# Block-major scratch layout for the layer-0 product, and row-tiled output-gate matmuls across two PSUM banks

A Trainium2 kernel in raw Bass, reviewed for correctness before it was run.

## The reference

~~~python
import numpy as np
import jax
import jax.numpy as jnp
def _softmax(x, axis=-1):
    return jax.nn.softmax(x, axis=axis)
def _gelu(x):
    return jax.nn.gelu(x, approximate=True)
def _silu(x):
    return jax.nn.silu(x)
def _sigmoid(x):
    return jax.nn.sigmoid(x)
def _layernorm(x, axis=-1, eps=1e-05):
    m = jnp.mean(x, axis=axis, keepdims=True)
    v = jnp.var(x, axis=axis, keepdims=True)
    return (x - m) / jnp.sqrt(v + eps)
def _scatter_add(tgt, idx, src, axis=0):
    return tgt.at[idx].add(src)
def _segment_sum(src, seg, n):
    return jax.ops.segment_sum(src, seg, n)
kernel_name = 'mk_conv_preact_d2_conv_nhwc128_r2_2c2d84'
def setup_inputs(seed: int=0):
    np.random.seed(seed)
    _w = jnp.asarray
    def _rec_inputs():
        import jax
        import jax.numpy as jnp
        _gk = jax.random.key(seed)
        x = -0.000125 + 0.9999 * jax.random.normal(jax.random.fold_in(_gk, 1), (1, 256, 256, 64), jnp.float32)
        return x
    x = _rec_inputs()
    def _L0_conv_setup():
        import jax, jax.numpy as jnp
        import numpy as np
        EPS = 1e-05
        def _ln(x, w, b):
            mu = jnp.mean(x, axis=-1, keepdims=True)
            var = jnp.var(x, axis=-1, keepdims=True)
            return (x - mu) * jax.lax.rsqrt(var + EPS) * w + b
        key = jax.random.key(seed)
        ks = jax.random.split(key, 10)
        B, N, C_Z, C_H = (1, 256, 64, 64)
        s = 0.02
        return {'z': jax.random.normal(ks[0], (B, N, N, C_Z), dtype=jnp.float32), 'mask': jnp.ones((B, N, N), dtype=jnp.float32), 'ln_in_w': jnp.ones((C_Z,), jnp.float32), 'ln_in_b': jnp.zeros((C_Z,), jnp.float32), 'w_ap': jax.random.normal(ks[1], (C_Z, C_H), jnp.float32) * s, 'b_ap': jnp.zeros((C_H,), jnp.float32), 'w_ag': jax.random.normal(ks[2], (C_Z, C_H), jnp.float32) * s, 'b_ag': jnp.ones((C_H,), jnp.float32), 'w_bp': jax.random.normal(ks[3], (C_Z, C_H), jnp.float32) * s, 'b_bp': jnp.zeros((C_H,), jnp.float32), 'w_bg': jax.random.normal(ks[4], (C_Z, C_H), jnp.float32) * s, 'b_bg': jnp.ones((C_H,), jnp.float32), 'w_g': jax.random.normal(ks[5], (C_Z, C_Z), jnp.float32) * s, 'b_g': jnp.ones((C_Z,), jnp.float32), 'w_z': jax.random.normal(ks[6], (C_H, C_Z), jnp.float32) * s, 'b_z': jnp.zeros((C_Z,), jnp.float32), 'ln_out_w': jnp.ones((C_H,), jnp.float32), 'ln_out_b': jnp.zeros((C_H,), jnp.float32)}
    _L0_conv_all = _L0_conv_setup()
    _L0_conv_in = {k: v for k, v in _L0_conv_all.items() if k in ('mask', 'ln_in_w', 'ln_in_b', 'w_ap', 'b_ap', 'w_ag', 'b_ag', 'w_bp', 'b_bp', 'w_bg', 'b_bg', 'w_g', 'b_g', 'w_z', 'b_z', 'ln_out_w', 'ln_out_b')}
    del _L0_conv_all
    def _L1_conv_setup():
        import jax, jax.numpy as jnp
        import numpy as np
        EPS = 1e-05
        AXIS = 1
        def _sparse_norm(x, alpha, beta):
            m = jnp.mean(x)
            v = jnp.var(x)
            nv = jax.lax.stop_gradient((x - m) * jax.lax.rsqrt(v + EPS))
            return alpha * nv + beta
        def _lin(x, W, b):
            return jnp.einsum('bijc,oc->bijo', x, W) + b
        key = jax.random.key(seed)
        ks = jax.random.split(key, 8)
        L, Cin, Cd = (256, 64, 64)
        g = 1.0 / np.sqrt(2.0)
        std_proj = g * np.sqrt(2.0 / (Cin + Cd))
        std_gate = np.sqrt(2.0 / (Cin + Cd))
        def w(k, o, i, s):
            return (jax.random.normal(k, (o, i), jnp.float32) * s).astype(jnp.float32)
        return {'z': jax.random.normal(ks[0], (1, L, L, Cin), jnp.float32), 'alpha_in': jnp.ones((1,), jnp.float32), 'beta_in': jnp.zeros((1,), jnp.float32), 'W_la': w(ks[1], Cd, Cin, std_proj), 'b_la': jnp.zeros((Cd,), jnp.float32), 'W_ga': w(ks[2], Cd, Cin, std_gate), 'b_ga': jnp.zeros((Cd,), jnp.float32), 'W_lb': w(ks[3], Cd, Cin, std_proj), 'b_lb': jnp.zeros((Cd,), jnp.float32), 'W_gb': w(ks[4], Cd, Cin, std_gate), 'b_gb': jnp.zeros((Cd,), jnp.float32), 'alpha_o': jnp.ones((1,), jnp.float32), 'beta_o': jnp.zeros((1,), jnp.float32), 'W_go': w(ks[5], Cin, Cin, std_gate), 'b_go': jnp.zeros((Cin,), jnp.float32), 'W_lo': w(ks[6], Cin, Cd, std_proj), 'b_lo': jnp.zeros((Cin,), jnp.float32)}
    _L1_conv_all = _L1_conv_setup()
    _L1_conv_in = {k: v for k, v in _L1_conv_all.items() if k in ('alpha_in', 'beta_in', 'W_la', 'b_la', 'W_ga', 'b_ga', 'W_lb', 'b_lb', 'W_gb', 'b_gb', 'alpha_o', 'beta_o', 'W_go', 'b_go', 'W_lo', 'b_lo')}
    del _L1_conv_all
    return {'x': x, 'L0_conv_mask': _L0_conv_in['mask'], 'L0_conv_ln_in_w': _L0_conv_in['ln_in_w'], 'L0_conv_ln_in_b': _L0_conv_in['ln_in_b'], 'L0_conv_w_ap': _L0_conv_in['w_ap'], 'L0_conv_b_ap': _L0_conv_in['b_ap'], 'L0_conv_w_ag': _L0_conv_in['w_ag'], 'L0_conv_b_ag': _L0_conv_in['b_ag'], 'L0_conv_w_bp': _L0_conv_in['w_bp'], 'L0_conv_b_bp': _L0_conv_in['b_bp'], 'L0_conv_w_bg': _L0_conv_in['w_bg'], 'L0_conv_b_bg': _L0_conv_in['b_bg'], 'L0_conv_w_g': _L0_conv_in['w_g'], 'L0_conv_b_g': _L0_conv_in['b_g'], 'L0_conv_w_z': _L0_conv_in['w_z'], 'L0_conv_b_z': _L0_conv_in['b_z'], 'L0_conv_ln_out_w': _L0_conv_in['ln_out_w'], 'L0_conv_ln_out_b': _L0_conv_in['ln_out_b'], 'L1_conv_alpha_in': _L1_conv_in['alpha_in'], 'L1_conv_beta_in': _L1_conv_in['beta_in'], 'L1_conv_W_la': _L1_conv_in['W_la'], 'L1_conv_b_la': _L1_conv_in['b_la'], 'L1_conv_W_ga': _L1_conv_in['W_ga'], 'L1_conv_b_ga': _L1_conv_in['b_ga'], 'L1_conv_W_lb': _L1_conv_in['W_lb'], 'L1_conv_b_lb': _L1_conv_in['b_lb'], 'L1_conv_W_gb': _L1_conv_in['W_gb'], 'L1_conv_b_gb': _L1_conv_in['b_gb'], 'L1_conv_alpha_o': _L1_conv_in['alpha_o'], 'L1_conv_beta_o': _L1_conv_in['beta_o'], 'L1_conv_W_go': _L1_conv_in['W_go'], 'L1_conv_b_go': _L1_conv_in['b_go'], 'L1_conv_W_lo': _L1_conv_in['W_lo'], 'L1_conv_b_lo': _L1_conv_in['b_lo']}
def reference(x, L0_conv_mask, L0_conv_ln_in_w, L0_conv_ln_in_b, L0_conv_w_ap, L0_conv_b_ap, L0_conv_w_ag, L0_conv_b_ag, L0_conv_w_bp, L0_conv_b_bp, L0_conv_w_bg, L0_conv_b_bg, L0_conv_w_g, L0_conv_b_g, L0_conv_w_z, L0_conv_b_z, L0_conv_ln_out_w, L0_conv_ln_out_b, L1_conv_alpha_in, L1_conv_beta_in, L1_conv_W_la, L1_conv_b_la, L1_conv_W_ga, L1_conv_b_ga, L1_conv_W_lb, L1_conv_b_lb, L1_conv_W_gb, L1_conv_b_gb, L1_conv_alpha_o, L1_conv_beta_o, L1_conv_W_go, L1_conv_b_go, L1_conv_W_lo, L1_conv_b_lo):
    import jax
    import jax.numpy as jnp
    def _L0_conv_ref(z, mask, ln_in_w, ln_in_b, w_ap, b_ap, w_ag, b_ag, w_bp, b_bp, w_bg, b_bg, w_g, b_g, w_z, b_z, ln_out_w, ln_out_b):
        import jax, jax.numpy as jnp
        import numpy as np
        EPS = 1e-05
        def _ln(x, w, b):
            mu = jnp.mean(x, axis=-1, keepdims=True)
            var = jnp.var(x, axis=-1, keepdims=True)
            return (x - mu) * jax.lax.rsqrt(var + EPS) * w + b
        m = mask[..., None]
        zn = _ln(z, ln_in_w, ln_in_b)
        a = m * jax.nn.sigmoid(zn @ w_ag + b_ag) * (zn @ w_ap + b_ap)
        b = m * jax.nn.sigmoid(zn @ w_bg + b_bg) * (zn @ w_bp + b_bp)
        p = jnp.einsum('bikc,bjkc->bijc', a, b)
        x = _ln(p, ln_out_w, ln_out_b) @ w_z + b_z
        g = jax.nn.sigmoid(zn @ w_g + b_g)
        return x * g
    def _L1_conv_ref(z, alpha_in, beta_in, W_la, b_la, W_ga, b_ga, W_lb, b_lb, W_gb, b_gb, alpha_o, beta_o, W_go, b_go, W_lo, b_lo):
        import jax, jax.numpy as jnp
        import numpy as np
        EPS = 1e-05
        AXIS = 1
        def _sparse_norm(x, alpha, beta):
            m = jnp.mean(x)
            v = jnp.var(x)
            nv = jax.lax.stop_gradient((x - m) * jax.lax.rsqrt(v + EPS))
            return alpha * nv + beta
        def _lin(x, W, b):
            return jnp.einsum('bijc,oc->bijo', x, W) + b
        zn = _sparse_norm(z, alpha_in, beta_in)
        a = jax.nn.sigmoid(_lin(zn, W_ga, b_ga)) * _lin(zn, W_la, b_la)
        b = jax.nn.sigmoid(_lin(zn, W_gb, b_gb)) * _lin(zn, W_lb, b_lb)
        if AXIS == 1:
            k = jnp.einsum('bitc,bjtc->bijc', a, b)
        else:
            k = jnp.einsum('btic,btjc->bijc', a, b)
        kn = _sparse_norm(k, alpha_o, beta_o)
        return jax.nn.sigmoid(_lin(zn, W_go, b_go)) * _lin(kn, W_lo, b_lo)
    def _gn(v, G=32, eps=1e-05):
        B_, H_, W_, C_ = v.shape
        g = v.reshape(B_, H_, W_, G, C_ // G)
        m = jnp.mean(g, axis=(1, 2, 4), keepdims=True)
        s = jnp.var(g, axis=(1, 2, 4), keepdims=True)
        return ((g - m) / jnp.sqrt(s + eps)).reshape(v.shape)
    def _ln_c(v, eps=1e-06):
        m = jnp.mean(v, axis=-1, keepdims=True)
        s = jnp.var(v, axis=-1, keepdims=True)
        return (v - m) / jnp.sqrt(s + eps)
    def _ln_t(v, eps=1e-05):
        m = jnp.mean(v, axis=-1, keepdims=True)
        s = jnp.var(v, axis=-1, keepdims=True)
        return (v - m) / jnp.sqrt(s + eps)
    def _to_tokens(v):
        B_, H_, W_, C_ = v.shape
        return v.reshape(B_, H_ * W_, C_)
    def _from_tokens(t, like):
        return t.reshape(like.shape)
    x = x + _L0_conv_ref(_gn(x), L0_conv_mask, L0_conv_ln_in_w, L0_conv_ln_in_b, L0_conv_w_ap, L0_conv_b_ap, L0_conv_w_ag, L0_conv_b_ag, L0_conv_w_bp, L0_conv_b_bp, L0_conv_w_bg, L0_conv_b_bg, L0_conv_w_g, L0_conv_b_g, L0_conv_w_z, L0_conv_b_z, L0_conv_ln_out_w, L0_conv_ln_out_b)
    x = x + _L1_conv_ref(_gn(x), L1_conv_alpha_in, L1_conv_beta_in, L1_conv_W_la, L1_conv_b_la, L1_conv_W_ga, L1_conv_b_ga, L1_conv_W_lb, L1_conv_b_lb, L1_conv_W_gb, L1_conv_b_gb, L1_conv_alpha_o, L1_conv_beta_o, L1_conv_W_go, L1_conv_b_go, L1_conv_W_lo, L1_conv_b_lo)
    return x
_drawn_inputs = setup_inputs
def setup_inputs(seed=0):
    import zlib
    import numpy as np
    out = dict(_drawn_inputs(seed))
    spreads = {'L0_conv_ln_in_w': (1.0, 0.6),
     'L0_conv_ln_in_b': (0.0, 0.1),
     'L0_conv_b_ap': (0.0, 0.1),
     'L0_conv_b_ag': (1.0, 0.6),
     'L0_conv_b_bp': (0.0, 0.1),
     'L0_conv_b_bg': (1.0, 0.6),
     'L0_conv_b_g': (1.0, 0.6),
     'L0_conv_b_z': (0.0, 0.1),
     'L0_conv_ln_out_w': (1.0, 0.2),
     'L0_conv_ln_out_b': (0.0, 0.461),
     'L1_conv_b_la': (0.0, 0.1),
     'L1_conv_b_ga': (0.0, 0.671),
     'L1_conv_b_lb': (0.0, 0.1),
     'L1_conv_b_gb': (0.0, 0.54),
     'L1_conv_b_go': (0.0, 0.436),
     'L1_conv_b_lo': (0.0, 0.1)}
    factors = {'L0_conv_w_ag': 29.796, 'L0_conv_w_bg': 26.196, 'L0_conv_w_g': 8.0}
    for name, (base, spread) in spreads.items():
        noise = np.random.default_rng([zlib.crc32(name.encode()), seed]).standard_normal(out[name].shape)
        drawn = base * np.exp(spread * noise) if base else spread * noise
        out[name] = jnp.asarray(drawn.astype(out[name].dtype))
    for name, factor in factors.items():
        out[name] = (out[name] * factor).astype(out[name].dtype)
    return out
~~~

## The kernel before

This version passed the check below.

Parts that the change does not touch are left out, as marked.

~~~python
import numpy as np
from contextlib import ExitStack
import concourse.bass as bass
from concourse import mybir
ROWS = 256
COLS = 256
CH = 64
P = 128
ROW = 2 * CH
GR = 4
NG = ROWS // GR
BANK = 512
CHUNK = 16
NQ = CH // CHUNK
LOAD_ROWS = 16
LOAD_SLOTS = 4
LG = LOAD_ROWS // GR
BR = 32
BG = BR // GR
NB = ROWS // BR
HR = 16
HG = HR // GR
HS = 4
AHEAD = 4
# ... lines 25 to 28 left out
ROUNDS = (10, 13, 14, 14, 13)
NT = len(ROUNDS)
FIRST = [sum(ROUNDS[:t]) for t in range(NT + 1)]
TG = max(ROUNDS)
TL = ROUNDS[-1]
CONST_ROW = 31
assert FIRST[NT] == NG and 2 * TG <= CONST_ROW
SUMS_LAG = 2
ROW_LAG = 4
SPREADS = [(FIRST[t + 1] + SUMS_LAG + ROW_LAG + u * ROUNDS[min(t + 1, NT - 1)] // ROUNDS[t], t, u)
           for t in range(NT) for u in range(ROUNDS[t])]
ROWS_AT = [sum(step <= FIRST[t + 1] + SUMS_LAG for step, _, _ in SPREADS) for t in range(NT)]
QW = 4 * CHUNK
PR = 2 * GR
NP = ROWS // PR
AP = 2
W_G = NQ * QW
W_Z = W_G + ROW
W_N = W_Z + ROW
E_G = NQ * 2 * QW
E_Z = E_G + ROW
E_N = E_Z + ROW
UB = 8
SPLIT_ROWS = ((0, 2, 4, 6), (0, 2, 3, 5, 7))
EPS = 1e-5
Z_SCALE = 2.0 ** 8
W_TOP = 2.0 ** 13
X1_TOP = 2.0 ** 9
W1_TOP = 2.0 ** -1
AB_TOP = 2.0 ** 14
assert CH * X1_TOP * W1_TOP == AB_TOP
BIAS_SHARE = W1_TOP / AB_TOP
C_ID, C_GM, C_ONES, C_E0, C_NE0, C_E1, C_E2, C_N = 0, 128, 256, 384, 385, 386, 387, 388
L_CM, L_DROP, L_SEL, L_EPS, L_ECOL, L_BSEL, L_N = 0, 128, 256, 320, 384, 512, 640
V_LNW, V_LNB, V_OW, V_OB, V_AI, V_BI, V_AO, V_BO, V_N = range(9)
def build(nc, x, mask, w0, w1, bias0, bias1, vecs, consts, norm_consts, spread, ones3, out):
    f32 = mybir.dt.float32
    bf16 = mybir.dt.bfloat16
    f16 = mybir.dt.float16
    i32 = mybir.dt.int32
    ALU = mybir.AluOpType
    ACT = mybir.ActivationFunctionType
    ds = bass.ds
    x_tok = x[0].rearrange("r (p q) c -> p r (q c)", q=2)
    x_runs = x[0].rearrange("(g r) (p w) c -> (r p) g (w c)", r=GR, w=2 * GR)
    out_runs = out[0].rearrange("(g r) (p w) c -> (r p) g (w c)", r=GR, w=2 * GR)
    p_dram = nc.dram_tensor("p_scratch", [P, CH // 2, 2 * ROWS * 2], f32, kind="Internal").ap()
    k_dram = nc.dram_tensor("k_scratch", [CH, ROWS, 2, P], f32, kind="Internal").ap()
    p_blocks = p_dram.rearrange("p c (q r e) -> p (c q) (r e)", q=2, e=2)
    ctx = ExitStack()
    with ctx:
        def sb(name, cols, dt=f32):
            return ctx.enter_context(nc.sbuf_tensor(name, [P, cols], dt))
        def sem(name):
            return ctx.enter_context(nc.semaphore(name))
        XT_ALL = sb("XT_ALL", NG * BANK)
        XT = XT_ALL[:, :].rearrange("p (r n) -> p r n", n=P)
        halves = XT_ALL[:, :].bitcast(f16)
        AB = sb("AB", 2 * 2 * CHUNK * ROWS)
        CF = sb("CF", C_N)
        RAW = sb("RAW", W_N)
        EFF = sb("EFF", E_N)
        BROW = sb("BROW", ROW, bf16)
        ONES3 = sb("ONES3", P, bf16)
        MS = sb("MS", 2 * BANK)
        S1 = sb("S1", BANK)
        WK = sb("WK", 8 * BANK)
        BIASR = sb("BIASR", W_G, bf16)
        REC = sb("REC", 6 * NG)
        rows_tmp = sb("rows_tmp", 2 * ROWS // 4)
        VEC = sb("VEC", V_N)
        T = sb("T", 36)
        table_tmp = sb("table_tmp", 12)
        PS = ctx.enter_context(nc.psum_tensor("PS", [P, 8, BANK], f32))
        w_hi, w_lo = (EFF[:, 0:E_Z].bitcast(f16)[:, i * E_Z:(i + 1) * E_Z] for i in range(2))
        def half(g, i):
            return halves[:, ds(g * (2 * BANK) + i * BANK, BANK)]
        def split_rows(layer, u):
            return u % UB in SPLIT_ROWS[layer]
# ... lines 108 to 125 left out
        NCF = part(L_N)
# ... lines 127 to 235 left out
        N_CONSTS = 6
# ... lines 237 to 246 left out
        LOWS_V = [u for u in range(TL) if u % 3 == 1]
# ... lines 248 to 251 left out
        def spread_banks(n):
            return PS[:, 4 + n % 2 * 2:6 + n % 2 * 2, 0:2 * P]
        def two(tile):
            return tile.rearrange("p (b n) -> p b n", b=2)
        MASKS_V = (1,)
        MASKS_P = 4 - len(MASKS_V)
# ... lines 258 to 263 left out
        HIGHS_V = (3,)
        HIGHS_A = 4 - len(HIGHS_V)
        def ab_rows(tile, n8, u):
            return tile[:, :, :, ds(n8 * (UB * PR) + u * PR, PR)]
        def mask_tile(eng, n4, u):
            rows = maskT[:, :, ds(n4 * (4 * PR) + u * PR, PR)]
            return eng.tensor_tensor(ab[:, :, :, ds(n4 * (4 * PR) + u * PR, PR)], sig[:, u],
                                     rows.unsqueeze(2).to_broadcast([P, 2, 2 * CHUNK, PR]), ALU.mult)
        def reached(eng, semaphore, value):
            if not isinstance(value, int) or value > 0:
                eng.wait_ge(semaphore, value)
        @block.sync
        def _(sp):
            def load_x(g, s):
                for h in range(2):
                    sp.dma_start(xg[:, s, h * LG // 2:(h + 1) * LG // 2, :],
                                 x_runs[:, ds(g + h * LG // 2, LG // 2), :]).then_inc(xs_in[s], 16)
            sp.dma_start(CF[:, :], consts).then_inc(ident_in, 16)
            load_x(0 * LG, 0)
# ... lines 283 to 286 left out
            load_x(3 * LG, 3)
            with sp.Fori(1, ROWS // LOAD_ROWS // LOAD_SLOTS) as t4:
                for s in range(LOAD_SLOTS):
                    g = sp.snap(t4 * (LOAD_SLOTS * LG) + s * LG)
                    sp.wait_ge(tr_done, t4 * (LG * LOAD_SLOTS) + LG * (s + 1 - LOAD_SLOTS))
                    load_x(g, s)
            for dst, src in ((NCF, norm_consts), (VEC[:, :], vecs), (RAW[:, :], w0),
                             (brow0[0:2, :], bias0), (spread_sb, spread), (ONES3[:, :], ones3)):
                sp.dma_start(dst, src).then_inc(consts_in, 16)
            for layer in range(2):
                if layer == 0:
                    sp.wait_ge(small_out, 4)
                    sp.dma_start(RAW[:, :], w1).then_inc(raw1_in, 16)
                def store_pair(q, pair):
                    sp.wait_ge(st_ready, q * CHUNK + (2 * pair + 2))
                    at_pair = q * (CHUNK // 2) + pair
                    if not isinstance(q, int):
                        at_pair = sp.snap(at_pair)
                    sp.dma_start(p_dram[:, ds(at_pair, 1), :],
                                 st[:, pair % 2].rearrange("p n e -> p (n e)").unsqueeze(1)
                                 ).then_inc(p_stored[pair % 2], 16)
                def store_k(q, c):
                    sp.wait_ge(st_ready, q * CHUNK + (c + 1 + CH))
                    at_c = q * CHUNK + c
                    if not isinstance(q, int):
                        at_c = sp.snap(at_c)
                    sp.dma_start(k_dram[ds(at_c, 1), :, :, :].rearrange("c (h m) q p -> m c h (q p)", h=2),
                                 st1[:, c % 4].rearrange("m (h n) -> m h n", h=2).unsqueeze(1)
                                 ).then_inc(k_stored[c % 4], 16)
                def load_p(row, s):
                    for h in range(4):
                        sp.dma_start(ptb[:, s, h * CH // 4:(h + 1) * CH // 4, :],
                                     p_blocks[:, h * CH // 4:(h + 1) * CH // 4, ds(row * 2, 2 * BR)]
                                     ).then_inc(p_in[s], 16)
                def load_rows(row, s):
                    for h in range(2):
                        sp.dma_start(xb[:, s, h * HR // 2:(h + 1) * HR // 2, :],
                                     x_tok[:, ds(row + h * HR // 2, HR // 2), :]).then_inc(xb_in[s], 16)
                if layer == 0:
                    with sp.Fori(0, NQ - 1) as q:
                        for pair in range(CHUNK // 2):
                            store_pair(q, pair)
                else:
                    with sp.Fori(0, NQ) as q:
                        for c in range(CHUNK):
                            store_k(q, c)
                    def load_k(b):
                        s = b % PS1
# ... lines 335 to 346 left out
                            load_k(b + PS1)
                        sp.wait_ge(ob_ready, (b + 1) * PG1)
                        sp.dma_start(out_runs[:, b * PG1:(b + 1) * PG1, :],
                                     ob[:, b % PS1].rearrange("p (g n) -> p g n", n=BANK)
                                     ).then_inc(ob_stored[b % PS1], 16)
                    for s in range(PS1):
                        sp.wait_ge(ob_stored[s], 16 * (NB1 // PS1))
                    break
                first_pieces = {0: (0, 16), 2: (16, 36), 4: (36, 56)}
                for pair in range(CHUNK // 2):
                    store_pair(NQ - 1, pair)
                    if pair in first_pieces:
                        lo, hi = first_pieces[pair]
                        stored = (CH - CHUNK + 2 * max((hi - CH + CHUNK) // 2, 0)) // 4
                        for s in range(2):
                            sp.wait_ge(p_stored[s], 16 * stored)
                        sp.wait_ge(ein_done, CH - CHUNK + hi // 8 + 1)
                        sp.dma_start(ptb[:, 0, lo:hi, :], p_blocks[:, lo:hi, 0:2 * BR]).then_inc(p_in[0], 16)
                for s in range(2):
                    sp.wait_ge(p_stored[s], 16 * (CH // 4))
                sp.dma_start(ptb[:, 0, 56:CH, :], p_blocks[:, 56:CH, 0:2 * BR]).then_inc(p_in[0], 16)
                load_rows(0, 0)
                load_rows(HR, 1)
                load_p(BR, 1)
                load_rows(2 * HR, 2)
                load_rows(3 * HR, 3)
                with sp.Fori(0, NB // 2 - 1) as b2:
                    for s in range(2):
                        for h in range(2):
                            slot = 2 * s + h
                            row = sp.snap(b2 * (2 * BR) + (slot * HR + HS * HR))
                            p_row = sp.snap(b2 * (2 * BR) + (s * BR + 2 * BR))
                            groups = sp.snap(b2 * (2 * BG) + ((slot + 1) * HG))
                            tiles = sp.snap(b2 * (2 * BG) + ((s + 1) * BG))
                            sp.wait_ge(x1tr_done, groups)
                            load_rows(row, slot)
                            if h == 0:
                                sp.wait_ge(tb_done, tiles)
                                load_p(p_row, s)
                sp.wait_ge(xadd_done, NG)
                sp.dma_start(brow1[0:2, :], bias1).then_inc(brow1_in, 16)
        @block.tensor
        def _(pe):
            def mm(dst, lhsT, rhs, start=True, stop=True):
                return nc.tensor.matmul(dst, lhsT, rhs, start=start, stop=stop)
            pe.wait_ge(ident_in, 16)
            def transpose_loads(t4):
                for s in range(LOAD_SLOTS):
                    for u in range(LG):
                        g = s * LG + u
                        if u == 0:
                            pe.wait_ge(xs_in[s], t4 * 32 + 32)
                        reached(pe, xt_ready, t4 * (LG * LOAD_SLOTS) + (g - 3))
                        for r in range(GR):
# ... lines 401 to 408 left out
            last.then_inc(mask_tr, 1)
            with pe.Fori(1, ROWS // LOAD_ROWS // LOAD_SLOTS) as t4:
                transpose_loads(t4)
            smalls = [0]
            def small(pairs):
                smalls[0] += 1
                pe.wait_ge(small_in, smalls[0])
                for args in pairs:
                    last = mm(*args)
                last.then_inc(small_out, 1)
            pe.wait_ge(mask_ready, 1)
# ... lines 420 to 480 left out
            for layer in range(2):
                free = sqp_ready if layer == 0 else st_ready
                def rows_times(bank, g, r, column):
                    dst = bank[:, r * ROW:(r + 1) * ROW]
                    hi, lo = (half(g, i)[:, r * P:(r + 1) * P] for i in range(2))
                    mm(dst, hi, w_hi[:, ds(column, ROW)], True, False)
                    mm(dst, hi, w_lo[:, ds(column, ROW)], False, False)
                    return mm(dst, lo, w_hi[:, ds(column, ROW)], False, True)
                def add_bias(q, n, first):
                    for t in range(2):
                        row = BIASR[t * CH:(t + 1) * CH, q * QW:(q + 1) * QW]
                        last = mm(PS[:, 2 * (n % 4) + t, :], ONES3[t * CH:(t + 1) * CH, :],
                                  row.unsqueeze(1).to_broadcast([CH, PR, QW]), first, not first)
                    return last
                def project(q, n, bias=True):
# ... lines 496 to 499 left out
                    else:
                        reached(pe, prod_done[layer], q * NP + (n - 3))
                    begun = layer == 1 and bias
                    if begun:
                        add_bias(q, n, True)
                    for r in range(PR):
                        g, at_r = 2 * n + r // GR, r % GR
                        hi, lo = (half(g, i)[:, at_r * P:(at_r + 1) * P] for i in range(2))
                        for i, (x, w) in enumerate(((hi, w_hi), (hi, w_lo), (lo, w_hi))):
                            if split_rows(layer, n):
                                ends = r == 0 and i == 0, r == PR - 1 and i == 2
                                for t in range(2):
                                    half_rows = slice(t * CH, (t + 1) * CH)
                                    last = mm(PS[:, 2 * s + t, r * QW:(r + 1) * QW], x[half_rows, :],
                                              w[half_rows, (2 * q + t) * QW:(2 * q + t + 1) * QW],
                                              ends[0] and not begun, ends[1] and (layer == 0 or begun))
                            else:
                                ends = at_r == 0 and i == 0, at_r == GR - 1 and i == 2
                                last = mm(PS[:, 2 * s + r // GR, at_r * ROW:(at_r + 1) * ROW], x,
                                          w[:, q * ROW:(q + 1) * ROW],
                                          ends[0] and not begun, ends[1] and (layer == 0 or begun))
                    if layer == 0 or begun:
                        last.then_inc(proj_done[layer], 1)
                def project_gate(g):
                    if layer == 0:
                        for r in range(GR):
                            last = rows_times(PS[:, g if g < AHEAD else g % 2, :], g, r, E_G)
                        last.then_inc(g_done, 1)
                    else:
                        bank, hi, lo = PS[:, g % 4, :], w_hi[:, E_G:E_Z], w_lo[:, E_G:E_Z]
                        mm(bank, hi, half(g, 0), True, False)
                        mm(bank, lo, half(g, 0), False, False)
                        mm(bank, hi, half(g, 1), False, True).then_inc(gate1_done, 1)
                def chunk(q):
                    for n in range(AP, NP):
                        project(q, n)
                    if q < NQ - 1:
                        for n in range(AP):
                            project(q + 1, n)
                    else:
                        for g in range(AHEAD):
                            pe.wait_ge(prod_done[layer], q * NP + (NP - 3 + g // 2))
                            project_gate(g)
# ... lines 543 to 549 left out
                    for c in range(CHUNK):
                        reached(pe, free, q * CHUNK + (max(c - 3, 0) + CH * layer))
                        for h in range(2):
                            dst = PS[:, 4 + c % 4, h * ROWS:(h + 1) * ROWS]
                            for kq in range(2):
                                if layer == 0:
                                    a, b = ab[:, kq, 2 * c, :], ab[:, kq, 2 * c + 1, :]
                                    last = mm(dst, b[:, h::2], a, kq == 0, kq == 1)
                                else:
                                    pairs = (ab_hi, ab_hi), (ab_hi, ab_lo), (ab_lo, ab_hi)
                                    for i, (a, b) in enumerate(pairs):
                                        last = mm(dst.rearrange("m (q p) -> m q p", q=2),
                                                  a[:, kq, 2 * c, h * P:(h + 1) * P],
                                                  b[:, kq, 2 * c + 1, :].rearrange("k (p q) -> k q p", q=2),
# ... lines 564 to 571 left out
                if layer == 0:
                    pe.wait_ge(lo_done, AHEAD)
                    pe.wait_ge(var_ready, NT + 1)
                for n in range(AP):
# ... lines 576 to 587 left out
                if layer == 1:
# ... lines 589 to 592 left out
                    for step in range(NG + 2):
                        g = step
                        if g < NG:
                            if g % PG1 == 0:
                                pe.wait_ge(kt_in[g // PG1 % PS1], 32 * (g // PG1 // PS1 + 1))
                            reached(pe, y1_done, g - 1)
                            mm(PS[:, 4 + g % 2, :], EFF[:, E_Z:E_N],
                               kt[:, g // PG1 % PS1, g % PG1 * BANK:(g % PG1 + 1) * BANK]).then_inc(z1_done, 1)
                        g = step + 2
                        if AHEAD <= g < NG:
                            pe.wait_ge(gate1_ready, g - 3)
                            project_gate(g)
# ... lines 605 to 610 left out
                                                           x1sum[:, g % 4, r:BANK:GR], ident)
                            last.then_inc(back_done, 1)
                    break
                w_out = EFF[:, E_Z:E_N]
                pe.wait_ge(free, CH)
                for step in range(NG + 3):
                    g = step
                    if g < NG:
                        pe.wait_ge(pn_done, g + 1)
                        pe.wait_ge(pn_done_p, g + 1)
                        reached(pe, pt_ready, g - 1)
                        for r in range(GR):
                            last = nc.tensor.transpose(PS[:, 4 + g % 2, r * P:(r + 1) * P], pn[:, g % 2, r, :], ident)
                        last.then_inc(tb_done, 1)
                    if AHEAD <= g < NG:
                        pe.wait_ge(sg_done, g - 1)
                        project_gate(g)
                    g = step - 1
                    if 0 <= g < NG:
                        pe.wait_ge(pt_ready, g + 1)
                        reached(pe, y_done, g - 1)
                        bank = PS[:, 6 + g % 2, :]
                        mm(bank, ONES3[:, :], BROW[:, :].unsqueeze(1).to_broadcast([P, GR, ROW]), True, False)
                        for r in range(GR):
                            last = mm(bank[:, r * P:(r + 1) * P], pt[:, g % 2, r * P:(r + 1) * P], w_out,
                                      False, r == GR - 1)
                        last.then_inc(z_done, 1)
                    g = step - 3
                    if 0 <= g < NG:
                        pe.wait_ge(xadd_done, g + 1)
                        if g < 2:
                            pe.wait_ge(sg_done, g + 3)
                        if g < NG - 2:
                            reached(pe, x1split_done, g - 1)
                        else:
                            pe.wait_ge(sg_done, NG)
                        for r in range(GR):
                            row = g * GR + r
                            last = nc.tensor.transpose(PS[:, new_x_bank(g), r * P:(r + 1) * P],
                                                       xb[:, row // HR % HS, row % HR, :], ident)
                        last.then_inc(x1tr_done, 1)
                pe.wait_ge(brow1_in, 16)
                pe.wait_ge(y_done, NG)
                pe.wait_ge(pt_ready, NG)
                mm(PS[:, 5, 0:W_G], ones[0:1, :], brow1[0:1, 0:W_G], True, False)
                mm(PS[:, 6, 2:3], brow1[0:2, W_Z:W_N], ones[0:2, 0:1])
                mm(PS[:, 6, 0:1], brow1[0:2, W_G:W_Z], ones[0:2, 0:1], True, False)
                small([(PS[:, 7, 0:1], group_mean, T[:, 0:1])])
                small([(PS[:, 7, 2:3], group_mean, T[:, 3:4])])
                small([(PS[:, 7, 4:6], ones, T[:, 10:12])])
        @block.scalar
        def _(act):
            def transposed(t4):
# ... lines 664 to 675 left out
            def load_table(function):
                nc.scalar.activation(table_tmp[:, tables[0]:tables[0] + 1], CF[:, C_ONES:C_ONES + 1], function)
                tables[0] += 1
            def root(n, dst, src, ahead=True):
                if ahead:
                    load_table(ACT.Sqrt)
# ... lines 682 to 707 left out
            for u in range(TL):
                n = NG - TL + u
                act.wait_ge(zn_done, n + 1)
                nc.scalar.activation(half(n, 0), zn[:, n % 8], ACT.Copy).then_inc(hi_done, 1)
            for layer in range(2):
                base = NQ * NG * layer
                def gates(q, n8, us):
                    for u in us:
                        n = q * NP + (n8 * UB + u)
                        act.wait_ge(proj_done[layer], n + 1)
                        if layer == 0:
                            tile = sig[:, u % 4]
                            reached(act, *masks_before(q * (NP // 4) + n8 * (UB // 4) - 1, u))
                        else:
                            tile = sig1[:, u]
                            reached(act, ablo_done, n - (UB - 1))
                            if u >= 4 and isinstance(n8, int):
                                reached(act, k_stored[u - 4], q * (16 * CHUNK // 4))
                                reached(act, acc_done, q * CHUNK + CH)
                        nc.scalar.activation(tile, unit(layer, u)[:, :, 0:2 * CHUNK, :],
                                             ACT.Sigmoid, scale=T[:, 22:23] if layer == 0 else T[:, 28:29]
                                             ).then_inc(sig_done, 1)
                        if layer == 1 and us != range(AP):
                            high(q, n8, u - 1)
                def high(q, n8, u):
# ... lines 733 to 735 left out
                def chunk(q, last=False):
# ... lines 737 to 740 left out
                    gates(q, 0, range(AP, UB))
                    with act.Fori(1, NP // UB) as n8:
                        gates(q, n8, range(UB))
                    if not last:
                        gates(q + 1, 0, range(AP))
                    for c in range(CHUNK):
                        s = (c // 2) % 2
                        act.wait_ge(ein_done, q * CHUNK + (c + 1 + CH * layer))
                        if layer == 1:
                            reached(act, k_stored[c % 4], q * (16 * CHUNK // 4) + 16 * (c // 4))
                            act.wait_ge(acc_done, q * CHUNK + (max(c - 3, 0) + CH))
                            nc.scalar.activation(st1[:, c % 4], PS[:, 4 + c % 4, :], ACT.Identity,
                                                 scale=T[:, 29:30]).then_inc(st_ready, 1)
                        else:
                            if c % 2 == 0:
                                reached(act, p_stored[s], q * (16 * CHUNK // 4) + 16 * (c // 4))
                                reached(act, acc_done, q * CHUNK + max(c - 2, 0))
                            nc.scalar.activation(st[:, s, :, c % 2], PS[:, 4 + c % 4, :], ACT.Copy
                                                 ).then_inc(st_ready, 1)
                            reached(act, acc_done, q * CHUNK + c)
                            nc.scalar.activation(sqp, PS[:, 4 + c % 4, :], ACT.Square).then_inc(sqp_ready, 1)
                gates(0, 0, range(AP))
                rounds(act, chunk, NQ, 1, lambda q: chunk(q, last=True))
                if layer == 1:
                    def gate1_steps(g0, ks, evictions):
                        for k in ks:
                            g = g0 + k
                            act.wait_ge(gate1_done, g + 1)
                            reached(act, o_done, g - 3)
                            nc.scalar.activation(gate1[:, k % 4], PS[:, k % 4, :], ACT.Sigmoid,
                                                 bias=T[:, 32:33], scale=T[:, 28:29]).then_inc(gate1_ready, 1)
                            if evictions:
                                evict(g - 4, k - 4)
                    def evict(g, k):
# ... lines 775 to 778 left out
                        nc.scalar.activation(ob[:, s, k % PG1 * BANK:(k % PG1 + 1) * BANK], PS[:, 6 + k % 2, :],
                                             ACT.Copy).then_inc(ob_ready, 1)
                    load_table(ACT.Sigmoid)
                    gate1_steps(0, range(AHEAD), False)
                    root(NT + 5, T[:, 5:6], T[:, 4:5])
                    load_table(ACT.Sigmoid)
                    gate1_steps(0, range(AHEAD, 16), True)
                    gate1_steps(16, range(16), True)
                    with act.Fori(2, NG // 16) as i:
                        gate1_steps(i * 16, range(16), True)
                    for k in range(AHEAD):
                        evict(NG - AHEAD + k, 16 - AHEAD + k)
                    break
                root(NT + 2, S1[:, :], sqp)
                load_table(ACT.Sigmoid)
                act.wait_ge(weights_ready, 1)
                for s in range(2):
                    act.wait_ge(p_stored[s], 16 * (CH // 4))
                def finish_steps(g0, n_steps, lo):
                    for k in range(n_steps):
                        g = g0 + k
                        if lo[0] <= k < lo[1]:
                            act.wait_ge(tb_done, g + 1)
                            reached(act, z_done, g - 1)
                            nc.scalar.activation(pt[:, k % 2], PS[:, 4 + k % 2, :], ACT.Copy).then_inc(pt_ready, 1)
                            ahead = isinstance(g, int) and g < AHEAD
                            act.wait_ge(g_done, g + 1)
                            reached(act, xadd_done, g - 3)
                            nc.scalar.activation(sg[k % 4], PS[:, k if ahead else k % 2, :], ACT.Sigmoid,
                                                 scale=T[:, 22:23]).then_inc(sg_done, 1)
                        if lo[2] <= k < lo[3]:
                            h = g - 4
                            act.wait_ge(x1tr_done, h + 1)
                            act.wait_ge(bn_done, h + (1 + NG))
                            bank = new_x_bank(h) if isinstance(h, int) else 2 + k % 2
                            nc.scalar.activation(half(h, 0), PS[:, bank, :], ACT.Identity, scale=T[:, 25:26]
                                                 ).then_inc(x1t_ready, 1)
                finish_steps(0, 16, (0, 16, 4, 16))
                with act.Fori(1, NG // 16) as i:
                    finish_steps(i * 16, 16, (0, 16, 0, 16))
                finish_steps(NG, 4, (0, 0, 0, 4))
                root(NT + 3, T[:, 5:6], T[:, 4:5])
                root(NT + 4, T[:, 17:18], T[:, 16:17], ahead=False)
                load_table(ACT.Sigmoid)
        @block.gpsimd
        def _(pool):
            def low(n):
                pool.wait_ge(hi_done, n + 1)
                nc.gpsimd.tensor_tensor(half(n, 1), zn[:, n % 8], half(n, 0), ALU.subtract).then_inc(lo_done, 1)
            for n in range(NG - TL):
                low(n)
# ... lines 830 to 838 left out
            pool.wait_ge(weights_ready, 1)
            def finish_steps(g0, n_steps, lo):
                for k in range(n_steps):
                    g = g0 + k
                    if lo[0] <= k < lo[1]:
                        s, u = (k // BG) % 2, k % BG
                        if u == 0:
                            pool.wait_ge(p_in[s], g0 * 4 + 64)
                        if k == 0:
                            reached(pool, rstd_ready, g0 // 16 if isinstance(g0, int) else quarter[0])
# ... lines 849 to 854 left out
                    if lo[2] <= k < lo[3]:
# ... lines 856 to 859 left out
                        rows = xb[:, slot, u * GR:(u + 1) * GR, :].rearrange("p r m -> p (r m)")
                        nc.gpsimd.tensor_tensor(rows, rows, sg[(k + 1) % 4], ALU.add).then_inc(xadd_done, 1)
            quarter = [0]
            finish_steps(0, 16, (0, 16, 3, 16))
# ... lines 864 to 882 left out
            def x1_sum(g, k):
                reached(pool, back_done, g - 3)
                nc.gpsimd.tensor_tensor(x1sum[:, k % 4], half(g, 0), half(g, 1), ALU.add).then_inc(x1sum_done, 1)
            for k in range(8):
                x1_sum(k, k)
# ... lines 888 to 891 left out
        def _(dve):
# ... lines 893 to 903 left out
            V = nc.vector
# ... lines 905 to 946 left out
            def split_weights(done):
# ... lines 948 to 959 left out
                for hi, lo, w in tiles[:-1]:
                    V.tensor_tensor(lo, w, hi, ALU.subtract).then_inc(dve_step, 1)
                steps[0] += len(tiles) - 1
                dve.wait_ge(dve_step, steps[0])
# ... lines 964 to 1023 left out
            def normalise(n):
# ... lines 1025 to 1036 left out
                if not last:
                    V.tensor_tensor(two(half(n, 0)), xt, spread_banks(n), ALU.mult).then_inc(hi_done, 1)
                elif u - 2 in LOWS_V:
                    low(u - 2)
            assert LOWS_V[-1] < TL - 2
            def low(u):
                n = NG - TL + u
                dve.wait_ge(hi_done, n + 1)
                V.tensor_tensor(half(n, 1), zn[:, n % 8], half(n, 0), ALU.subtract).then_inc(lo_done_v, 1)
            for n in range(NG):
                for t in range(NT):
# ... lines 1048 to 1058 left out
            for layer in range(2):
# ... lines 1060 to 1075 left out
                def chunk(q):
                    with dve.Fori(0, NP // UB) as n8:
                        products(q, n8)
                    for c in range(CHUNK):
                        s = (c // 2) % 2
                        dve.wait_ge(st_ready, q * CHUNK + (c + 1 + CH * layer))
                        if layer == 0:
                            reached(dve, acc_done, q * CHUNK + c)
                            V.tensor_tensor(S1[:, :], S1[:, :], st[:, s, :, c % 2], ALU.add).then_inc(s1_done, 1)
                            dve.wait_ge(sqp_ready, q * CHUNK + (c + 1))
                            dve.wait_ge(s1_done, q * CHUNK + (c + 1))
                            V.tensor_tensor(S2, S2, sqp, ALU.add).then_inc(acc_done, 1)
                        else:
                            V.bn_stats(REC[:, ds((q * CHUNK + c) * 6, 6)], st1[:, c % 4]).then_inc(acc_done, 1)
                if layer == 0:
                    dve.wait_ge(lo_done, low_count(TL - 1))
# ... lines 1092 to 1096 left out
                if layer == 0:
# ... lines 1098 to 1102 left out
                    def rstd_rows(i):
                        def rows(tile):
                            return tile.rearrange("p (q r) -> p q r", q=2)[:, :, i * ROWS // 4:(i + 1) * ROWS // 4]
                        r, w = rows(S1[:, :]), rows_tmp[:, :].rearrange("p (q r) -> p q r", q=2)
# ... lines 1107 to 1111 left out
                else:
# ... lines 1113 to 1138 left out
                    break
                def finish_steps(g0, n_steps, lo):
                    for k in range(n_steps):
                        g = g0 + k
                        if lo[0] <= k < lo[1]:
                            s, u = (k // BG) % 2, k % BG
                            if u == 0:
                                dve.wait_ge(p_in[s], g0 * 4 + 64)
                            reached(dve, tb_done, g - 1)
                            src = ptb[:, s].rearrange("p (c q) (r e) -> p q c r e", q=2, e=2)
# ... lines 1149 to 1155 left out
                        if lo[2] <= k < lo[3]:
                            h = g - 2
                            dve.wait_ge(z_done, h + 1)
                            dve.wait_ge(sg_done, h + 1)
                            tile = sg[(k + 2) % 4]
                            V.tensor_tensor(tile, PS[:, 6 + k % 2, :], tile, ALU.mult).then_inc(y_done, 1)
                        split(k, g, lo)
                        if lo[4] <= k < lo[5]:
                            h = g - 4
                            dve.wait_ge(x1tr_done, h + 1)
                            bank = new_x_bank(h) if isinstance(h, int) else 2 + k % 2
                            V.bn_stats(REC[:, ds(h * 6, 6)], PS[:, bank, :]).then_inc(bn_done, 1)
                def split(k, g, lo):
                    if lo[6] <= k < lo[7]:
                        h = g - 5
# ... lines 1171 to 1249 left out
def kernel(**inputs):
# ... lines 1251 to 1289 left out
    args = [nc.dram_tensor(n, v.shape, mybir.dt.from_np(v.dtype), kind="ExternalInput").ap()
            for n, v in arrays.items()]
    out = nc.dram_tensor("out", (1, ROWS, COLS, CH), mybir.dt.float32, kind="ExternalOutput").ap()
# ... lines 1293 to 1296 left out
~~~

## The change

The layer-0 product scratch in DRAM becomes block-major, so that each 32-row block a partition reads back is contiguous. Each channel pair is stored by two DMAs, one per pixel of the pair, and `load_p` moves 4 KiB runs instead of 256-byte pieces. The layer-0 output gate from group `AHEAD` on contracts only the 64 partitions of each pixel. The two halves run as separate row tiles into banks 0 and 1, and one sigmoid gathers both banks into the usual row layout.

~~~diff
--- before.py
+++ after.py
@@ -71,11 +71,11 @@
     ds = bass.ds
     x_tok = x[0].rearrange("r (p q) c -> p r (q c)", q=2)
     x_runs = x[0].rearrange("(g r) (p w) c -> (r p) g (w c)", r=GR, w=2 * GR)
     out_runs = out[0].rearrange("(g r) (p w) c -> (r p) g (w c)", r=GR, w=2 * GR)
-    p_dram = nc.dram_tensor("p_scratch", [P, CH // 2, 2 * ROWS * 2], f32, kind="Internal").ap()
+    p_dram = nc.dram_tensor("p_scratch", [P, NB, CH // 2, 2, 2 * BR], f32, kind="Internal").ap()
     k_dram = nc.dram_tensor("k_scratch", [CH, ROWS, 2, P], f32, kind="Internal").ap()
-    p_blocks = p_dram.rearrange("p c (q r e) -> p (c q) (r e)", q=2, e=2)
+    p_blocks = p_dram.rearrange("p b c q n -> p b (c q) n")
     ctx = ExitStack()
     with ctx:
         def sb(name, cols, dt=f32):
             return ctx.enter_context(nc.sbuf_tensor(name, [P, cols], dt))
@@ -301,23 +301,25 @@
                     sp.wait_ge(st_ready, q * CHUNK + (2 * pair + 2))
                     at_pair = q * (CHUNK // 2) + pair
                     if not isinstance(q, int):
                         at_pair = sp.snap(at_pair)
-                    sp.dma_start(p_dram[:, ds(at_pair, 1), :],
-                                 st[:, pair % 2].rearrange("p n e -> p (n e)").unsqueeze(1)
-                                 ).then_inc(p_stored[pair % 2], 16)
+                    tile = st[:, pair % 2].rearrange("p n e -> p (n e)").rearrange("p (q b n) -> p q b n", q=2, b=NB)
+                    for q2 in range(2):
+                        sp.dma_start(p_dram[:, :, ds(at_pair, 1), q2, :], tile[:, q2].unsqueeze(2)
+                                     ).then_inc(p_stored[pair % 2], 16)
                 def store_k(q, c):
                     sp.wait_ge(st_ready, q * CHUNK + (c + 1 + CH))
                     at_c = q * CHUNK + c
                     if not isinstance(q, int):
                         at_c = sp.snap(at_c)
                     sp.dma_start(k_dram[ds(at_c, 1), :, :, :].rearrange("c (h m) q p -> m c h (q p)", h=2),
                                  st1[:, c % 4].rearrange("m (h n) -> m h n", h=2).unsqueeze(1)
                                  ).then_inc(k_stored[c % 4], 16)
-                def load_p(row, s):
+                def load_p(block, s):
                     for h in range(4):
-                        sp.dma_start(ptb[:, s, h * CH // 4:(h + 1) * CH // 4, :],
-                                     p_blocks[:, h * CH // 4:(h + 1) * CH // 4, ds(row * 2, 2 * BR)]
+                        piece = slice(h * CH // 4, (h + 1) * CH // 4)
+                        sp.dma_start(ptb[:, s, piece, :].rearrange("p c n -> p (c n)").unsqueeze(1),
+                                     p_blocks[:, ds(block, 1), piece, :].rearrange("p b c n -> p b (c n)")
                                      ).then_inc(p_in[s], 16)
                 def load_rows(row, s):
                     for h in range(2):
                         sp.dma_start(xb[:, s, h * HR // 2:(h + 1) * HR // 2, :],
@@ -358,32 +360,32 @@
                     if pair in first_pieces:
                         lo, hi = first_pieces[pair]
                         stored = (CH - CHUNK + 2 * max((hi - CH + CHUNK) // 2, 0)) // 4
                         for s in range(2):
-                            sp.wait_ge(p_stored[s], 16 * stored)
+                            sp.wait_ge(p_stored[s], 32 * stored)
                         sp.wait_ge(ein_done, CH - CHUNK + hi // 8 + 1)
-                        sp.dma_start(ptb[:, 0, lo:hi, :], p_blocks[:, lo:hi, 0:2 * BR]).then_inc(p_in[0], 16)
+                        sp.dma_start(ptb[:, 0, lo:hi, :], p_blocks[:, 0, lo:hi, :]).then_inc(p_in[0], 16)
                 for s in range(2):
-                    sp.wait_ge(p_stored[s], 16 * (CH // 4))
-                sp.dma_start(ptb[:, 0, 56:CH, :], p_blocks[:, 56:CH, 0:2 * BR]).then_inc(p_in[0], 16)
+                    sp.wait_ge(p_stored[s], 32 * (CH // 4))
+                sp.dma_start(ptb[:, 0, 56:CH, :], p_blocks[:, 0, 56:CH, :]).then_inc(p_in[0], 16)
                 load_rows(0, 0)
                 load_rows(HR, 1)
-                load_p(BR, 1)
+                load_p(1, 1)
                 load_rows(2 * HR, 2)
                 load_rows(3 * HR, 3)
                 with sp.Fori(0, NB // 2 - 1) as b2:
                     for s in range(2):
                         for h in range(2):
                             slot = 2 * s + h
                             row = sp.snap(b2 * (2 * BR) + (slot * HR + HS * HR))
-                            p_row = sp.snap(b2 * (2 * BR) + (s * BR + 2 * BR))
+                            p_block = sp.snap(b2 * 2 + (s + 2))
                             groups = sp.snap(b2 * (2 * BG) + ((slot + 1) * HG))
                             tiles = sp.snap(b2 * (2 * BG) + ((s + 1) * BG))
                             sp.wait_ge(x1tr_done, groups)
                             load_rows(row, slot)
                             if h == 0:
                                 sp.wait_ge(tb_done, tiles)
-                                load_p(p_row, s)
+                                load_p(p_block, s)
                 sp.wait_ge(xadd_done, NG)
                 sp.dma_start(brow1[0:2, :], bias1).then_inc(brow1_in, 16)
         @block.tensor
         def _(pe):
@@ -520,11 +522,20 @@
                                           ends[0] and not begun, ends[1] and (layer == 0 or begun))
                     if layer == 0 or begun:
                         last.then_inc(proj_done[layer], 1)
                 def project_gate(g):
-                    if layer == 0:
+                    if layer == 0 and g < AHEAD:
                         for r in range(GR):
-                            last = rows_times(PS[:, g if g < AHEAD else g % 2, :], g, r, E_G)
+                            last = rows_times(PS[:, g, :], g, r, E_G)
+                        last.then_inc(g_done, 1)
+                    elif layer == 0:
+                        for r in range(GR):
+                            hi, lo = (half(g, i)[:, r * P:(r + 1) * P] for i in range(2))
+                            for i, (x, w) in enumerate(((hi, w_hi), (hi, w_lo), (lo, w_hi))):
+                                for q in range(2):
+                                    rows = slice(q * CH, (q + 1) * CH)
+                                    last = mm(PS[:, q, r * CH:(r + 1) * CH], x[rows, :],
+                                              w[rows, E_G + q * CH:E_G + (q + 1) * CH], i == 0, i == 2)
                         last.then_inc(g_done, 1)
                     else:
                         bank, hi, lo = PS[:, g % 4, :], w_hi[:, E_G:E_Z], w_lo[:, E_G:E_Z]
                         mm(bank, hi, half(g, 0), True, False)
@@ -622,9 +633,9 @@
                         for r in range(GR):
                             last = nc.tensor.transpose(PS[:, 4 + g % 2, r * P:(r + 1) * P], pn[:, g % 2, r, :], ident)
                         last.then_inc(tb_done, 1)
                     if AHEAD <= g < NG:
-                        pe.wait_ge(sg_done, g - 1)
+                        pe.wait_ge(sg_done, g)
                         project_gate(g)
                     g = step - 1
                     if 0 <= g < NG:
                         pe.wait_ge(pt_ready, g + 1)
@@ -752,9 +763,9 @@
                             nc.scalar.activation(st1[:, c % 4], PS[:, 4 + c % 4, :], ACT.Identity,
                                                  scale=T[:, 29:30]).then_inc(st_ready, 1)
                         else:
                             if c % 2 == 0:
-                                reached(act, p_stored[s], q * (16 * CHUNK // 4) + 16 * (c // 4))
+                                reached(act, p_stored[s], q * (32 * CHUNK // 4) + 32 * (c // 4))
                                 reached(act, acc_done, q * CHUNK + max(c - 2, 0))
                             nc.scalar.activation(st[:, s, :, c % 2], PS[:, 4 + c % 4, :], ACT.Copy
                                                  ).then_inc(st_ready, 1)
                             reached(act, acc_done, q * CHUNK + c)
@@ -792,9 +803,9 @@
                 root(NT + 2, S1[:, :], sqp)
                 load_table(ACT.Sigmoid)
                 act.wait_ge(weights_ready, 1)
                 for s in range(2):
-                    act.wait_ge(p_stored[s], 16 * (CH // 4))
+                    act.wait_ge(p_stored[s], 32 * (CH // 4))
                 def finish_steps(g0, n_steps, lo):
                     for k in range(n_steps):
                         g = g0 + k
                         if lo[0] <= k < lo[1]:
@@ -803,10 +814,15 @@
                             nc.scalar.activation(pt[:, k % 2], PS[:, 4 + k % 2, :], ACT.Copy).then_inc(pt_ready, 1)
                             ahead = isinstance(g, int) and g < AHEAD
                             act.wait_ge(g_done, g + 1)
                             reached(act, xadd_done, g - 3)
-                            nc.scalar.activation(sg[k % 4], PS[:, k if ahead else k % 2, :], ACT.Sigmoid,
-                                                 scale=T[:, 22:23]).then_inc(sg_done, 1)
+                            if ahead:
+                                nc.scalar.activation(sg[k % 4], PS[:, k, :], ACT.Sigmoid,
+                                                     scale=T[:, 22:23]).then_inc(sg_done, 1)
+                            else:
+                                nc.scalar.activation(sg[k % 4].rearrange("p (r q c) -> p r q c", r=GR, q=2),
+                                                     PS[:, 0:2, 0:GR * CH].rearrange("p q (r c) -> p r q c", r=GR),
+                                                     ACT.Sigmoid, scale=T[:, 22:23]).then_inc(sg_done, 1)
                         if lo[2] <= k < lo[3]:
                             h = g - 4
                             act.wait_ge(x1tr_done, h + 1)
                             act.wait_ge(bn_done, h + (1 + NG))
~~~

## The check

The check is the build for the chip, then a run in the instruction-level simulator with its race detector on. The run must end, and the outputs must be finite and agree with the reference within bounds. The ways it can end:

A. it passes
B. a data race: two accesses to the same memory (SBUF, PSUM or DRAM) that nothing orders, a PSUM bank conflict among them
C. a semaphore race: a wait that different increments can meet, or an increment or clear that is not ordered with a wait and can change what the wait sees
D. deadlock or hang: instructions wait on each other for ever, whether the build finds the cycle, the simulator stops, or the run times out
E. NaN or inf turns up in an output or on the way
F. wrong values: finite, but they differ from the reference by more than the check allows
G. a read of memory that was never written or still holds another tile's data, or an access out of bounds
H. the build refuses the kernel: no space, an operand or instruction that the hardware rules do not allow, or a check of the builder such as low-precision accumulation
I. the chip stops the program with an error

## The review, before the run

**Scratch layout.** An `st` slot is `(n e)` with n = h·256 + i, so 1024 elements split as q(2) × b(8) × 64.
- The store pairs `tile[:, q2].unsqueeze(2)`, [128,8,1,64], with `p_dram[:, :, ds(at_pair, 1), q2, :]`, also [128,8,1,64].
- In `p_blocks`, c has stride 128 and q stride 64, so `(c q)` merges. Index 2·pair+q and inner `(r e)` match the consumer's `"p (c q) (r e) -> p q c r e"`.
- `load_p` has [128,1,1024] on both sides. The block index 2·b2+s+2 is the old row divided by 32.
- All 8·32·2·64 elements per partition are written, so no NaN is read.

**`p_stored` counts.** Each slot gets 16 pairs × 2 DMAs × 16 = 512 = `32 * (CH // 4)`.
- One chunk adds 4·32 = 128 = `32 * CHUNK // 4` per slot, and `32 * (c // 4)` counts the earlier pairs of that slot.
- ScalarE waits for both halves before refilling a slot. The next stores follow its `st_ready`, so a later store cannot meet an earlier wait.
- The early pieces wait for 12, 12 and 14 stores per slot (384, 384, 448). At pair 4, slot 0 has 15 issued, but the fifteenth follows ScalarE's own wait for 448. Slot 1 has exactly 14.
- Piece 36:56 needs pairs up to 27, which is 14 per slot.
- Stores still in flight touch pairs 24 and above, at addresses disjoint from the early reads.
- `p_in[0]` still gets four increments of 16.

**Gate banks.** For g ≥ 4 each gate writes both banks 0 and 1, so the old wait of g−1 would be too weak. The new `pe.wait_ge(sg_done, g)` requires every earlier sigmoid to have finished.
- Gate 4 waits for 4, so the two-bank form cannot overwrite unread gates 0 and 1.
- New-x transposes use banks 2/3. The last two wait for `sg_done` = 64 before they can take a gate bank.

**Row tiles.** The PSUM page of the Trainium skill says different row tiles must not write one bank at once. Here q picks both the row tile and the bank, as in the existing `split_rows` path. Each (q, r) group stops before the next `start` in its bank. A later start clears bits and leaves data, as the old per-row groups already relied on.

**Deadlock from the tighter wait.** PE step g now needs ScalarE's sigmoid g−1.
- That needs `tb_done` g and `g_done` g, both from step g−1. It also needs `z_done` g−2, where step g−1 already gave g−1.
- It needs `xadd_done` g−4, whose `y_done` g−4 rests on z and sg of group g−5.
- ScalarE's preceding x1t is group g−6, transposed at PE step g−3. Its `bn_stats` needs nothing from PE step g. There is no cycle.

**Sigmoid shape.** Input and output are [128,4,2,64], three free dimensions, as many as the existing `sig` activations use. The output lands at r·128 + q·64 + c, where the z product and residual expect it. Groups 0 to 3 keep the one-bank form on both engines. Loop trips with a register g correctly take the two-bank form.

**Numerics.** Dropping the off-diagonal 64×64 blocks is exact only if the `E_G` weights, folded bias included, are block-diagonal. The old result was right for independent pixels, so the off-diagonal data terms vanish. A bias spread over all 128 rows would escape that argument. The two-row `brow` layout, with `L_BSEL`, and the projections' half-row contraction both point to a bias kept in its own half.

**Least trusted.** The folded gate bias in `EFF` comes first, as its construction is not shown. Next is any unseen wait on `p_stored` still counting 16 per pair. The visible consumers are covered: ScalarE waits for 512, and GpSimd and VectorE wait on `p_in`, whose last piece follows both full `p_stored` waits.

Chances: A 0.87, B 0.03, C 0.01, D 0.02, E 0.01, F 0.03, G 0.01, H 0.02, I 0.00.

Forecast: A

## The result

The version passed the check. It also gave the right result on a Trainium2 chip.

## Which parts matter

Each of these was run through the same check:

- the change without its part at lines 305 to 319 (from `sp.dma_start(p_dram[:, ds(at_pair, 1), :],`) of the kernel before: was refused by the build ("IndexError: For AP AP { tensor: Py(0x7f1c9702ec00), offset: Int(0), ap: BoxedI64Pairs([[32768, 128], [4096, 8], [128, 32], [64, 2], [1, 64]]), const_val: None, runtime_checks: RuntimeChecks(None), dep_tracking_offset: None }, index DynSlice(start=RuntimeValue(val=BinaryOp(left=RuntimeValue(val=RegisterHandles(handles=(RegisterHandle(name="SP_SP___fori_143_i_snap_146", engine=SP),)), min_val=0, max_val=2, guaranteed_mod_val=0, out_of_modulus=1), right=RuntimeValue(val=8, min_val=8, max_val=8, guaranteed_mod_val=0, out_of_modulus=8), op=mult), min_val=0, m")
- the change without its part at lines 796 to 808 (from `act.wait_ge(p_stored[s], 16 * (CH // 4))`) of the kernel before: gave wrong values ("output 0 (1, 256, 256, 64): relative error 6.516e-02 (under 2e-2 is asked for); farthest at (0, 87, 193, 34): -0.8693220019340515 for -0.2724381685256958")

## Why

The change has two halves: a new DRAM layout for the layer-0 product, and a gate that uses two PSUM banks.

**Layout.** Store and load index the same five-dimensional `p_scratch`. The `st` slot splits as q(2) × b(8) × 64, and each store writes one `q2` plane. `p_blocks` merges `(c q)` because the pair stride is 128 and the q stride is 64. A loaded 32-row block is therefore contiguous and keeps the `(c q) (r e)` order that VectorE unpacks. The run without the part at lines 305 to 319, which kept the old store and the old `load_p`, was refused with an `IndexError` whose AP shows exactly these strides; its index, a multiple of 8, is the store's `at_pair`. That shows the old store cannot address the new tensor; it says nothing about the counts.

**Store counts.** Each pair now gives two increments of 16, so a slot ends at 16 · 32 = 512, which is `32 * (CH // 4)`. The early pieces wait for 12, 12 and 14 pairs per slot. At pair 4, slot 0 has 15 pairs issued. The fifteenth cannot help meet 448, because ScalarE filled that slot only after its own wait, 3 · 128 + 64 = 448. Leaving `16 * stored` in SyncE's waits would have asked for only half the increments; that slip alone was not run.

**Gate banks.** From g = 4 every gate writes banks 0 and 1. `pe.wait_ge(sg_done, g)` requires sigmoids 0 to g−1 to have finished. The old g−1 left sigmoid g−1 free to be still reading, which was right for alternating banks and would be a race with shared ones. That slip was not run.

The tighter wait closes no cycle. In code order, sigmoid g−1 needs `tb_done` g, `g_done` g and `z_done` g−2. TensorE supplies all three by the end of step g−1, before it reaches the wait of step g. The sigmoid also waits for `xadd_done` g−4, which concerns group g−5 and earlier.

**Row tiles.** `PS[:, q, r * CH:(r + 1) * CH]` gives each 64-row half its own bank. In each bank the three products of one r start and stop before the next r starts. A start clears the written-bits and keeps finished columns.

**Gate reader.** Gate g ≥ 4 fills only columns 0 to 255 of each bank, four rows of one pixel. The new sigmoid gathers `PS[:, 0:2, 0:GR * CH]` into `(r q c)`. The run without the part at lines 796 to 808 kept the one-bank read and gave relative error 6.516e-02. The old form takes one pixel's four rows as alternating pixels, and reads 256 columns that the gate did not write. The farthest point, row 87, lies in group 21, where the two-bank form applies.

That run also kept ScalarE's `p_stored` wait at 256. `p_in[0]` reaches 64 only after SyncE's full waits of 512, and ScalarE's first `tb_done` follows from it. The misread gate is enough to explain the error, but the run does not separate the two.

**Numerics.** Dropping the off-diagonal 64×64 blocks is exact only if `E_G` holds zeros there, folded bias included. The code that builds it is left out above. The pass shows agreement within the bound, not exact equality.

## On a chip

A simulator pass leaves open whether the two row tiles, which can run at once in the array, keep their PSUM writes apart on silicon. The Trainium skill's PSUM page says that different row tiles writing one bank × quadrant at the same time raise an error, or silently give wrong sums for very narrow outputs. Here q selects both tile and bank, and the run on a Trainium2 chip gave the right result.

## The review in hindsight

The forecast was right. The deciding step was treating the gate as one unit: both banks written by every later gate, `sg_done` raised from g−1 to g, and the sigmoid reading [128,4,2,64] back into the old order. The run with the old sigmoid, which also kept ScalarE's old `p_stored` wait, gave wrong values; that fits the need for the new reader but does not test the `sg_done` wait.

The slot-0 count at pair 4 was also worked out rather than assumed. It noticed a fifteenth pair already issued and found the ScalarE wait that covers it.

The block-diagonal `E_G` was rightly marked as inferred. Nothing in the runs shows a flaw in the review.

## What to carry to other kernels

When a producer moves from alternating banks to writing both banks each time, recount the wait that lets it overwrite, and change the reader's access pattern with it; a reader left on the old pattern can give finite wrong values. When one DMA becomes two on a semaphore, rescale every wait on that semaphore and check that later transfers cannot fill in for earlier ones. When a matmul is split into row tiles, check that no two of them can write one PSUM bank × quadrant at the same time.
